# A change to a kernel

A Trainium2 kernel in Tile for eight cores. Each change is traced through the code before it is run; then its result is given, and at the end why.

## The inputs

From the reference program:

~~~python
kernel_name = 'mk_seq_preln_d2_jaxref_r4_a160ed'
~~~

The reference program's inputs, by name, type and shape, before any split over the cores:

~~~text
L0_attn_x: bfloat16 [2, 2048, 256]
L0_attn_Wqkv: bfloat16 [768, 256]
L0_attn_Wproj: bfloat16 [256, 256]
L0_attn_bproj: bfloat16 [256]
L0_ffn_gate_w: bfloat16 [8, 256]
L0_ffn_w1: bfloat16 [8, 256, 256]
L0_ffn_w3: bfloat16 [8, 256, 256]
L0_ffn_w2: bfloat16 [8, 256, 256]
L1_attn_Wq: bfloat16 [256, 256]
L1_attn_Wk: bfloat16 [256, 256]
L1_attn_Wv: bfloat16 [256, 256]
L1_attn_Wo: bfloat16 [256, 256]
L1_ffn_centroid: bfloat16 [8, 256]
L1_ffn_Wg: bfloat16 [8, 256, 684]
L1_ffn_bg: bfloat16 [8, 684]
L1_ffn_W1: bfloat16 [8, 256, 684]
L1_ffn_b1: bfloat16 [8, 684]
L1_ffn_W2: bfloat16 [8, 684, 256]
L1_ffn_b2: bfloat16 [8, 256]
~~~

## The kernel

This version passes the check below. Parts that the changes do not touch are left out, as marked.

~~~python
import math
import ml_dtypes
import numpy as np
from concourse import mybir
BF = mybir.dt.bfloat16
F32 = mybir.dt.float32
U32 = mybir.dt.uint32
AF = mybir.ActivationFunctionType
OP = mybir.AluOpType
AX = mybir.AxisListType
ALL = [list(range(8))]
CORES = ("core_a", "core_b", "hbm")
def input_shard_spec():
    return {
        "L0_attn_x": (None, CORES, None),
        "L0_ffn_w1": (CORES, None, None),
        "L0_ffn_w3": (CORES, None, None),
        "L0_ffn_w2": (CORES, None, None),
        "L1_attn_Wq": (CORES, None),
        "L1_attn_Wk": (CORES, None),
        "L1_attn_Wv": (CORES, None),
        "L1_attn_Wo": (CORES, None),
    }
def _consts():
# ... lines 25 to 34 left out
    iota = np.tile(np.arange(8.0)[None, :], (128, 1))
# ... lines 36 to 40 left out
def kernel(tc, ins, outs):
    nc = tc.nc
    V, S, G, T, Y = nc.vector, nc.scalar, nc.gpsimd, nc.tensor, nc.sync
# ... lines 44 to 48 left out
    with ExitStack() as es:
        cp = es.enter_context(tc.sbuf_pool(name="const", bufs=1))
        sp = es.enter_context(tc.sbuf_pool(name="small", bufs=3))
# ... lines 52 to 55 left out
        ET = mybir.EngineType
        es.enter_context(tc.manual_schedule(engines={ET.PE, ET.Activation, ET.DVE, ET.Pool}))
        rot = [0]
        def pm(shape, dt, name):
            rot[0] = (rot[0] + 1) % 3
            return px(shape, dt, name) if rot[0] == 2 else pg(shape, dt, name)
        def pg(shape, dt, name):
            return pp.tile(shape, dt, name=name, tag="gu", bufs=2)
        def px(shape, dt, name):
            return pp.tile(shape, dt, name=name, tag="x", bufs=1)
        def psc(shape, dt, name):
            return pp.tile(shape, dt, name=name, tag="sc", bufs=2)
        xin = l0.tile([128, 4, 256], BF, name="xin")
        Y.dma_start(out=xin[:], in_=ins["L0_attn_x"].rearrange("b (i p) d -> p (b i) d", p=128))
        cb = cp.tile([128, 264], BF, name="cb")
        S.dma_start(out=cb[:], in_=cb_d[:, :])
        rows = l0.tile([1, 256], BF, name="rows")
        S.dma_start(out=rows[:], in_=ins["L0_attn_bproj"][:].rearrange("(o d) -> o d", o=1))
        wl = l0.tile([128, 3, 2, 256], BF, name="wl")
        wqkv = l0.tile([128, 6, 256], BF, name="wqkv", tag="wqkv")
        cf = cp.tile([128, cf_np.shape[1]], F32, name="cf")
# ... lines 77 to 81 left out
        wa = l0.tile([128, 256], BF, name="wa")
        for m, nm in enumerate(("Wq", "Wk", "Wv", "Wo")):
            Y.dma_start(out=wa[32 * m:32 * m + 32, :], in_=ins["L1_attn_" + nm][:, :])
        wpr = l0.tile([128, 2, 256], BF, name="wpr")
        Y.dma_start(out=wpr[:], in_=ins["L0_attn_Wproj"].rearrange("(c p) d -> p c d", p=128))
        gc = cp.tile([16, 256], BF, name="gc")
        Y.dma_start(out=gc[0:8, :], in_=ins["L0_ffn_gate_w"][:, :])
        Y.dma_start(out=gc[8:16, :], in_=ins["L1_ffn_centroid"][:, :])
        brow = cp.tile([128, 128], BF, name="brow")
# ... lines 91 to 94 left out
        b2r = cp.tile([8, 256], BF, name="b2r")
# ... lines 96 to 102 left out
        iota8 = cf[:, 13:21]
        eneg, epos, ee = cf[:, 21:25], cf[:, 25:29], cf[:, 29:33]
        id16 = cf[0:16, 33:49]
        onesf = cf[:, 49:177]
        onesb = cp.tile([1, 128], BF, name="onesb")
        V.memset(onesb[:], 1.0)
        vext = l0.tile([128, 4, 2, 129], BF, name="vext")
        V.memset(vext[:, :, :, 128:129], 1.0)
        vmes, kmes, kall, vall = [], [], [], []
        for b in range(2):
            vmes.append(cp.tile([128, 2, 16, 17], BF, name=f"vme{b}"))
            kmes.append(cp.tile([128, 2, 256], BF, name=f"kme{b}"))
            kall.append(cp.tile([128, 8, 512], BF, name=f"ka{b}"))
            vall.append(cp.tile([128, 8, 544], BF, name=f"va{b}"))
            V.memset(vmes[b][:, :, :, 16:17], 1.0)
        wg = cp.tile([128, 2, 43 * 128], BF, name="wg")
        wu = cp.tile([128, 2, 43 * 128], BF, name="wu")
        def load_gu():
            for c in range(2):
                for w, nm in ((wg, "L1_ffn_Wg"), (wu, "L1_ffn_W1")):
                    for h in range(2):
                        Y.dma_start(out=w[:, c, h * 2736:(h + 1) * 2736].rearrange("p (e h) -> p e h", e=4),
                                    in_=ins[nm][4 * h:4 * h + 4, c * 128:(c + 1) * 128, :].rearrange("e p h -> p e h"))
        span = [(684 * e // 128, (684 * e + 683) // 128) for e in range(8)]
        need = [b // 4 for _, b in span]
        last_q = (43 - 1) // 4
        x1 = cp.tile([128, 4, 256], F32, name="x1")
        x2 = cp.tile([128, 4, 256], F32, name="x2")
        neglead, lead1 = cf[:, 181:182], cf[:, 182:183]
        EPS = 1e-6
        def ln(src, n, tag):
            st = sp.tile([128, n, 6], F32, name="st", tag="st" + tag)
            mv = sp.tile([128, n, 2], F32, name="mv", tag="mv" + tag)
            for t in range(n):
                V.bn_stats(st[:, t], src(t))
            for t in range(n):
                V.bn_aggr(mv[:, t], st[:, t])
            rs = sp.tile([128, n], F32, name="rs", tag="rs" + tag)
            ve = sp.tile([128, n], F32, name="ve", tag="ve" + tag)
            V.tensor_scalar(ve[:], mv[:, :, 1], 1e-5, None, op0=OP.add)
            G.tensor_tensor(rs[:], ve[:], eneg[:, :n], op=OP.pow)
            return mv, rs
        def pw(src, expo, n, tag):
            o = sp.tile([128, n], F32, name="pw", tag="pw" + tag)
            G.tensor_tensor(o[:], src, expo[:, :n], op=OP.pow)
            return o
        def top2(lg, tag):
            m8 = sp.tile([128, 8], F32, name="m8", tag="m8" + tag)
            i8 = sp.tile([128, 8], U32, name="i8", tag="i8" + tag)
            f8 = sp.tile([128, 2], F32, name="f8", tag="f8" + tag)
            V.max(m8[:], lg)
            V.max_index(i8[:], m8[:], lg)
            V.tensor_copy(f8[:], i8[:, 0:2])
            return m8, f8
        def weights(dst, f8, th, half):
            w01 = sp.tile([128, 2], F32, name="w01", tag="w01")
            V.tensor_scalar(w01[:, 0:1], th[:], 0.5 * half, 0.5 * half, op0=OP.mult, op1=OP.add)
            V.tensor_scalar(w01[:, 1:2], th[:], -0.5 * half, 0.5 * half, op0=OP.mult, op1=OP.add)
            t1 = sp.tile([128, 8], F32, name="t1", tag="t1")
            t2 = sp.tile([128, 8], F32, name="t2", tag="t2")
            V.tensor_scalar(t1[:], iota8, f8[:, 0:1], w01[:, 0:1], op0=OP.is_equal, op1=OP.mult)
            V.tensor_scalar(t2[:], iota8, f8[:, 1:2], w01[:, 1:2], op0=OP.is_equal, op1=OP.mult)
            V.tensor_add(dst, t1[:], t2[:])
        def bcast(dst, src):
            with tc.collective(replica_groups=ALL, shared_outs=[dst[:]], sems=1) as cc:
                (r0,) = cc.sems
                n = cc.remote_dma_broadcast_einops(dst[:], src, remote_sem=r0, repeat="R p f -> S p R f")
                cc.wait_inc(r0, n, acquire=[dst[:]])
        wqkvT = l0.tile([128, 2, 768], BF, name="wqkvT")
        xnT = l0.tile([128, 2, 512], BF, name="xnT")
        wmA = l0.tile([128, 1024], BF, name="wmA")
        wmB = l0.tile([128, 768], BF, name="wmB")
        wallA = cp.tile([128, 8, 1024], BF, name="wallA", tag="wallA")
        wallB = cp.tile([128, 8, 768], BF, name="wallB", tag="wallB")
        mv, rs = ln(lambda t: xin[:, t], 4, "a")
        tpw = pm([128, 2, 2, 2, 128], BF, "tpw")
        for k in range(2):
            for c in range(2):
                for e in range(2):
# ... lines 182 to 184 left out
        xn = l0.tile([128, 4, 256], BF, name="xn")
        for t in range(4):
            V.tensor_scalar(xn[:, t], xin[:, t], mv[:, t, 0:1], rs[:, t:t + 1], op0=OP.subtract, op1=OP.mult)
        tps = []
        for c in range(2):
# ... lines 190 to 201 left out
        phk = l0.tile([128, 4, 256], BF, name="phk")
        kvs = l0.tile([128, 4, 17], F32, name="kvs")
        kva = l0.tile([128, 8, 68], F32, name="kva")
# ... lines 205 to 212 left out
        for b in range(2):
            kvp = kvps[b]
            ek = l0.tile([128, 2, 256], BF, name="ek", bufs=2)
            S.activation(ek[:], kvp[:, :, 0:256], AF.Exp)
            S.copy(vext[:, 2 * b:2 * b + 2, :, 0:128], kvp[:, :, 256:512].rearrange("p i (g m) -> p i g m", g=2))
            V.tensor_scalar(ek[:], ek[:], 1.0, None, op0=OP.min)
            V.scalar_tensor_tensor(phk[:, 2 * b:2 * b + 2], kvp[:, :, 0:256], 0.0, ek[:], op0=OP.max, op1=OP.add)
        qT = l0.tile([128, 2, 512], BF, name="qT")
        qp = psc([128, 2, 512], F32, "qp")
        kps = []
        for b in range(2):
# ... lines 224 to 228 left out
            km = l0.tile([128, 2, 8, 16], BF, name="km", bufs=2)
            V.tensor_mul(km[:], kp[:, :, 0:128].rearrange("p g (h m) -> p g h m", h=8), mask8.unsqueeze(1).unsqueeze(3).to_broadcast([128, 2, 8, 16]))
            V.tensor_reduce(kvs[:, 2 * b:2 * b + 2, 0:16], km[:].rearrange("p g h m -> p g m h"), axis=AX.X, op=OP.add)
            V.tensor_copy(kvs[:, 2 * b:2 * b + 2, 16:17], kp[:, :, 128:129])
        bcast(kva, kvs[:].rearrange("p a b -> p (a b)"))
# ... lines 234 to 238 left out
        bbs = l0.tile([128, 256], BF, name="bbs")
# ... lines 240 to 242 left out
        eq = l0.tile([128, 2, 512], BF, name="eq", tag="wqkv")
        S.activation(eq[:], qp[:], AF.Exp)
        V.tensor_scalar(eq[:], eq[:], 1.0, None, op0=OP.min)
        V.scalar_tensor_tensor(qT[:], qp[:], 0.0, eq[:], op0=OP.max, op1=OP.add)
        tpw = pm([128, 2, 2, 128], BF, "tpw2")
        for c in range(2):
# ... lines 249 to 256 left out
        wprT = l0.tile([128, 2, 256], BF, name="wprT")
# ... lines 258 to 262 left out
        gcT = cp.tile([128, 2, 16], BF, name="gcT")
# ... lines 264 to 267 left out
        kvr = l0.tile([128, 4, 17], F32, name="kvr")
        V.tensor_reduce(kvr[:].rearrange("p a b -> p (a b)"), kva[:].rearrange("p r f -> p f r"), axis=AX.X, op=OP.add)
        kvbd = l0.tile([128, 4, 8, 17], BF, name="kvbd")
        for b in range(2):
            V.tensor_mul(kvbd[:, 2 * b:2 * b + 2], kvr[:, 2 * b:2 * b + 2].unsqueeze(2).to_broadcast([128, 2, 8, 17]),
                         mask8.unsqueeze(1).unsqueeze(3).to_broadcast([128, 2, 8, 17]))
        def out0(b):
# ... lines 275 to 281 left out
            den = sp.tile([128, 2, 16], F32, name="den")
            V.tensor_scalar(den[:], o17[:, :, :, 16], 1e-6, None, op0=OP.add)
            V.reciprocal(den[:], den[:])
            oa = l0.tile([128, 2, 16, 16], BF, name="oa", bufs=2)
# ... lines 286 to 292 left out
            oT = l0.tile([128, 2, 2, 128], BF, name="oT", bufs=2)
# ... lines 294 to 301 left out
        we0 = cp.tile([128, 4, 8], F32, name="we0")
        x2Ts = {}
        def moe0_head(b):
            mv, rs = ln(lambda t: x1[:, 2 * b + t], 2, "b")
            yield
            xms = []
            for i in range(2):
                xm = wp.tile([128, 256], BF, name="xm", bufs=2)
                xms.append(xm)
                V.tensor_scalar(xm[:], x1[:, 2 * b + i], mv[:, i, 0:1], rs[:, i:i + 1], op0=OP.subtract, op1=OP.mult)
            yield
            x2T = wp.tile([128, 2, 256], BF, name="x2T", bufs=2)
# ... lines 314 to 320 left out
        def moe0_route(b):
# ... lines 322 to 328 left out
            m8 = sp.tile([128, 2, 8], F32, name="rm8")
            i8 = sp.tile([128, 2, 8], U32, name="ri8")
            f8 = sp.tile([128, 2, 2], F32, name="rf8")
            dif = sp.tile([128, 2], F32, name="rdif")
            for i in range(2):
                V.max(m8[:, i], lp[:, i])
            for i in range(2):
                V.max_index(i8[:, i], m8[:, i], lp[:, i])
            V.tensor_sub(dif[:], m8[:, :, 0], m8[:, :, 1])
            V.tensor_copy(f8[:], i8[:, :, 0:2])
            yield
            th = sp.tile([128, 2], F32, name="rth")
            S.activation(th[:], dif[:], AF.Tanh, scale=0.5)
            yield
            w = sp.tile([128, 2, 2], F32, name="rw")
            V.tensor_scalar(w[:, 0], th[:], 0.5 * half, 0.5 * half, op0=OP.mult, op1=OP.add)
            V.tensor_scalar(w[:, 1], th[:], -0.5 * half, 0.5 * half, op0=OP.mult, op1=OP.add)
            tk = sp.tile([128, 2, 2, 8], F32, name="rtk")
            for k in range(2):
# ... lines 348 to 351 left out
        def moe0_gu(b, e):
            x2T = x2Ts[b]
            gu = psc([128, 2, 2, 256], F32, "gu")
            for k in range(2):
                for f in range(2):
                    for c in range(2):
                        T.matmul(gu[:, k, f], wallA[:, e, k * 512 + c * 256 + f * 128:k * 512 + c * 256 + f * 128 + 128], x2T[:, c], start=(c == 0), stop=(c == 1))
            sg = l0.tile([128, 2, 256], BF, name="sg", bufs=2)
            S.activation(sg[:], gu[:, 0], AF.Silu)
            hh = wp.tile([128, 2, 256], BF, name="hh", bufs=2)
            V.tensor_mul(hh[:], sg[:], gu[:, 1])
            return hh
        def moe0_dn(b, e, hh, alloc):
# ... lines 365 to 368 left out
            if alloc is pm and (b == 1 or e < 6):
                ys = l0.tile([128, 2, 256], BF, name="ys", bufs=2)
# ... lines 371 to 374 left out
            for i in range(2):
                t = 2 * b + i
                V.scalar_tensor_tensor(x1[:, t], dp[:, i], we0[:, t, e:e + 1], x1[:, t], op0=OP.mult, op1=OP.add)
        EARLY = 3
        def moe0_late(b):
            x2T = x2Ts[b]
            prev = None
            for e in range(EARLY, 8):
                gu = []
                for k in range(2):
                    gp = pg([128, 2, 256], F32, "g0")
                    for f in range(2):
                        for c in range(2):
                            T.matmul(gp[:, f], wallA[:, e, k * 512 + c * 256 + f * 128:k * 512 + c * 256 + f * 128 + 128], x2T[:, c], start=(c == 0), stop=(c == 1))
                    gu.append(gp)
                    if k == 0:
                        th = wp.tile([128, 2, 256], BF, name="th0", bufs=2)
                        S.activation(th[:], gp[:], AF.Tanh, scale=0.5)
                        yield
                ga = wp.tile([128, 2, 256], BF, name="ga0", bufs=2)
                V.scalar_tensor_tensor(ga[:], th[:], 1.0, gu[0][:], op0=OP.add, op1=OP.mult)
                hh = wp.tile([128, 2, 256], BF, name="hh", bufs=2)
                V.scalar_tensor_tensor(hh[:], ga[:], 0.5, gu[1][:], op0=OP.mult, op1=OP.mult)
                if prev is not None:
                    moe0_dn(b, e - 1, prev, px)
                prev = hh
                yield
            yield
            moe0_dn(b, 7, prev, px)
            yield
        waT = cp.tile([128, 2, 4, 256], BF, name="waT")
        qpad = cp.tile([128, 2, 2, 4, 256], BF, name="qpad")
        qss = []
        qwait = [False]
        def prep(b):
            st = sp.tile([128, 2, 6], F32, name="pst")
            mv = sp.tile([128, 2, 2], F32, name="pmv")
            for i in range(2):
                V.bn_stats(st[:, i], x1[:, 2 * b + i])
            for i in range(2):
                V.bn_aggr(mv[:, i], st[:, i])
            rs = sp.tile([128, 2], F32, name="prs")
            V.tensor_scalar(rs[:], mv[:, :, 1], 1e-5, None, op0=OP.add)
            G.tensor_tensor(rs[:], rs[:], eneg[:, :2], op=OP.pow)
            yield
            yield
            spt = wp.tile([128, 2, 256], F32, name="spt", bufs=1)
            ss = sp.tile([128, 2], F32, name="ss")
            sqj = wp.tile([128, 256], BF, name="sqj", bufs=1)
            for i in range(2):
                V.tensor_scalar(spt[:, i], x1[:, 2 * b + i], mv[:, i, 0:1], rs[:, i:i + 1], op0=OP.subtract, op1=OP.mult)
                V.tensor_scalar(spt[:, i], spt[:, i], -8.0, 8.0, op0=OP.max, op1=OP.min)
                if b == 0:
                    S.activation(sqj[:, 1:256], spt[:, i, 1:256], AF.Square, accum_out=ss[:, i:i + 1])
                else:
                    V.scalar_tensor_tensor(sqj[:, 1:256], spt[:, i, 1:256], 1.0, spt[:, i, 1:256], op0=OP.mult, op1=OP.mult, accum_out=ss[:, i:i + 1])
            yield
            rt3 = sp.tile([128, 3, 2], F32, name="rt3")
            V.tensor_scalar(rt3[:, 0], ss[:], 1.0, EPS, op0=OP.add, op1=OP.add)
            V.tensor_scalar(rt3[:, 1], ss[:], EPS, 2.0 * EPS + EPS * EPS, op0=OP.add, op1=OP.max)
            V.tensor_scalar(rt3[:, 2], ss[:], EPS, None, op0=OP.max)
            G.tensor_tensor(rt3[:], rt3[:], epos[:, 0:2].unsqueeze(1).to_broadcast([128, 3, 2]), op=OP.pow)
            yield
            yield
            yield
            z = sp.tile([128, 2], F32, name="z")
            w_ = sp.tile([128, 2], F32, name="w_")
            V.tensor_scalar(z[:], rt3[:, 0], 1.0 + EPS, None, op0=OP.max)
            V.tensor_add(w_[:], z[:], rt3[:, 1])
            lnw = sp.tile([128, 2], F32, name="lnw")
            d0 = sp.tile([128, 2], F32, name="d0")
            dn = sp.tile([128, 2], F32, name="dn")
            V.tensor_sub(d0[:], rt3[:, 0], z[:])
            V.tensor_scalar(dn[:], rt3[:, 2], EPS, None, op0=OP.add)
            V.reciprocal(dn[:], dn[:])
            yield
            yield
            S.activation(lnw[:], w_[:], AF.Ln)
            yield
            fv = sp.tile([128, 2], F32, name="fv")
            V.scalar_tensor_tensor(fv[:], lnw[:], 0.001, dn[:], op0=OP.max, op1=OP.mult)
            vb = wp.tile([128, 2, 256], BF, name="vb")
# ... lines 457 to 460 left out
            vT = wp.tile([128, 2, 256], BF, name="vT")
# ... lines 462 to 467 left out
            def projmm(which):
                pr = pm([128, 2, 256], F32, "pr")
                for g in range(2):
                    for c in range(2):
                        T.matmul(pr[:, g], waT[:, c, which, g * 128:(g + 1) * 128], vT[:, c], start=(c == 0), stop=(c == 1))
                return pr
            def proj(which, pr=None):
                cl = wp.tile([128, 2, 256], BF, name="cl", bufs=2)
                pr = pr or projmm(which)
                V.tensor_scalar(cl[:], pr[:], lo5, hi5, op0=OP.max, op1=OP.min)
                sq = wp.tile([128, 2, 256], BF, name="sq", bufs=2)
                V.tensor_mul(sq[:], cl[:], cl[:])
                return cl, sq
            def lead(sq, alloc=pm):
                sm = alloc([128, 2, 256], F32, "sm")
                T.matmul(sm[:].rearrange("p g t -> p (g t)"), bsum, sq[:].rearrange("p g t -> p (g t)"), start=True, stop=True)
                x0 = wp.tile([128, 2, 256], BF, name="x0", bufs=2)
                S.activation(x0[:], sm[:], AF.Sqrt, bias=xb1)
                return x0
            def vproj():
                vp = pm([128, 2, 256], F32, "vp")
                for i in range(2):
                    for c in range(2):
                        T.matmul(vp[:, i], vT[:, c, i * 128:(i + 1) * 128], waT[:, c, 2], start=(c == 0), stop=(c == 1))
                return vp
            def kfin(x0):
                V.scalar_tensor_tensor(kmes[b][:], x0[:], neglead, clk[:], op0=OP.mult, op1=OP.add)
                bcast(kall[b], kmes[b][:].rearrange("p a b -> p (a b)"))
            def vfin(vp, cpy):
                cpy(vmes[b][:, :, :, 0:16], vp[:].rearrange("p i (h m) -> p i h m", h=16))
                bcast(vall[b], vmes[b][:].rearrange("p a b c -> p (a b c)"))
            qs = wp.tile([128, 2, 256], BF, name="qs", bufs=2)
            qss.append(qs)
            if b == 0:
# ... lines 502 to 508 left out
                vfin(vp, S.copy)
                V.scalar_tensor_tensor(qs[:], x0q[:], lead1, clq[:], op0=OP.mult, op1=OP.add)
                for p_ in range(4):
                    if p_ % 2:
                        S.mul(qpad[:, b, :, p_], qs[:], par[p_])
                    else:
                        V.tensor_scalar(qpad[:, b, :, p_], qs[:], par[p_], None, op0=OP.mult)
                return
            xe = wp.tile([128, 2, 2, 8, 16], BF, name="xe", bufs=1)
            V.memset(xe[:], 0.0)
            def roots(sq, sign):
# ... lines 520 to 524 left out
                sr = sp.tile([128, 32], F32, name="sr")
                V.tensor_scalar(sr[:], sm[:].rearrange("p a b c -> p (a b c)"), 1.0 + EPS, None, op0=OP.add)
                yield
                for k in range(4):
                    G.tensor_tensor(sr[:, 8 * k:8 * k + 8], sr[:, 8 * k:8 * k + 8], epos[:, 0:1].to_broadcast([128, 8]), op=OP.pow)
                    yield
                    if sign > 0:
# ... lines 532 to 557 left out
            yield
            for p_ in range(4):
                V.tensor_scalar(qpad[:, b, :, p_], qs[:], par[p_], None, op0=OP.mult)
            yield
        def drain(it):
            for _ in it:
                pass
        def chain(*its):
            for it in its:
                yield from it
        bcol = cp.tile([128, 2, 43], BF, name="bcol")
        bcolf = cp.tile([128, 2, 43], F32, name="bcolf")
        csqb = cp.tile([128, 8], F32, name="csqb")
        def late_consts():
# ... lines 572 to 578 left out
            csq = sp.tile([16, 1], F32, name="csq")
            cj = wp.tile([16, 256], BF, name="cj")
            V.scalar_tensor_tensor(cj[:], gc[:], 1.0, gc[:], op0=OP.mult, op1=OP.mult, accum_out=csq[:])
            cdg = sp.tile([16, 16], F32, name="cdg")
# ... lines 583 to 589 left out
        def idle(n):
            for _ in range(n):
                yield
        def wat_copies():
            wat = wallB[:, :, 512:768].rearrange("p r (c m e) -> p c m r e", c=2, m=4)
            for c in range(2):
                for m in range(4):
                    G.tensor_copy(waT[:, c, m].rearrange("p (r e) -> p r e", r=8), wat[:, c, m])
                yield
        o0, o1, h0 = out0(0), out0(1), moe0_head(0)
        h1 = moe0_head(1)
        for it in (o0, o1, o0, o0, o1, o0, o1, h0, o1, h0, h0, h1):
            next(it)
        drain(wat_copies())
        r0 = moe0_route(0)
        next(r0)
        next(r0)
        hp = moe0_gu(0, 0)
        side = chain(idle(2), h1, moe0_route(1))
        for e in range(1, 8):
# ... lines 610 to 612 left out
            hp = hn
            next(side, None)
        moe0_dn(0, 7, hp, pm)
        drain(side)
# ... lines 617 to 627 left out
        def load_wd():
            for h, es_ in enumerate(((0, 1, 3, 4), (2, 5, 6, 7))):
                n = sum(span[e][1] - span[e][0] + 1 for e in es_)
                wd = cp.tile([128, n, 256], BF, name=f"wd{h}", tag=("wallB", "wallA")[h])
                base, edges = 0, set()
                for e in es_:
                    j0, j1 = span[e]
                    wds[e] = (wd, base)
                    if 684 * e > 128 * j0:
                        edges.add(base)
                    edges.add(base + j1 - j0)
                    base += j1 - j0 + 1
                for k in sorted(edges):
# ... lines 641 to 655 left out
        def gate_gu():
            V.memset(wg[:, :, 5472:5504], 0.0)
            V.memset(wu[:, :, 5472:5504], 0.0)
            for w in (wg, wu):
                for c in range(2):
                    for h in range(2):
                        V.tensor_copy(w[0:1, c, h * 2736:h * 2736 + 1], vall[0][0:1, 0, 0:1])
            load_gu()
        cond = []
        def flag():
            mx = sp.tile([128, 2, 2], F32, name="mx")
            for b in range(2):
                V.tensor_reduce(mx[:, 0, b:b + 1], kmes[b][:].rearrange("p a b -> p (a b)"), axis=AX.X, op=OP.min)
                yield from idle(4)
                V.tensor_reduce(mx[:, 1, b:b + 1], qss[b][:].rearrange("p a b -> p (a b)"), axis=AX.X, op=OP.max)
                yield from idle(4)
            m2 = sp.tile([128, 2], F32, name="m2")
            V.tensor_reduce(m2[:, 0:1], mx[:, 0], axis=AX.X, op=OP.min)
            V.tensor_reduce(m2[:, 1:2], mx[:, 1], axis=AX.X, op=OP.max)
            fl = cp.tile([128, 8, 2], F32, name="fl")
# ... lines 676 to 678 left out
            fm = sp.tile([128, 2], BF, name="fm")
            V.tensor_reduce(fm[:, 0:1], fl[:, :, 0], axis=AX.X, op=OP.min)
            V.tensor_reduce(fm[:, 1:2], fl[:, :, 1], axis=AX.X, op=OP.max)
            yield
# ... lines 683 to 685 left out
            f2_ = sp.tile([1, 2], F32, name="f2_")
            V.tensor_reduce(f2_[:, 0:1], ft[:, 0], axis=AX.X, op=OP.min)
            V.tensor_reduce(f2_[:, 1:2], ft[:, 1], axis=AX.X, op=OP.max)
            V.tensor_scalar(f2_[:, 0:1], f2_[:, 0:1], -1.0, f2_[:, 1:2], op0=OP.mult, op1=OP.mult)
            V.tensor_scalar(f2_[:, 0:1], f2_[:, 0:1], 80.0, None, op0=OP.is_gt)
            bad = cp.tile([1, 1], mybir.dt.int32, name="bad")
# ... lines 692 to 698 left out
        def emit_scores(s):
            blk, g, r, c = steps[s]
            b, i = blk // 2, blk % 2
            kk = kall[b][:].rearrange("p r (g t) -> p r g t", g=2)
            sc = psc([128, 2, 4, 128], F32, "scr")
            for j in range(2):
                T.matmul(sc[:, j], kk[64 * j:64 * j + 64, r, g, c * 128:(c + 1) * 128],
                         qpad[64 * j:64 * j + 64, b, g, :, i * 128:(i + 1) * 128], start=True, stop=True)
            scs[s] = sc
        def emit_exp(s):
            pt = wq.tile([128, 2, 4, 128], BF, name="pt", bufs=3 + 2)
            S.activation(pt[:].rearrange("p a b c -> p (a b c)"), scs.pop(s)[:].rearrange("p a b c -> p (a b c)"), AF.Exp, scale=0.25)
            pts[s] = pt
        def emit_av(s):
# ... lines 713 to 715 left out
            if first:
                avs[blk] = pp.tile([128, 16, 17], F32, name="av", tag="av", bufs=1)
            av = avs[blk]
            vv = vall[blk // 2][:].rearrange("p r (c h m) -> p r c h m", c=2, h=16)
            pt = pts.pop(s)
            for j in range(2):
                for p_ in range(4):
                    h = 8 * g + 4 * j + p_
                    T.matmul(av[:, h], pt[:, j, p_], vv[:, r, c, h], start=first, stop=(r == 7 and c == 1), skip_group_check=True)
                    first = False
            if last:
                rec = sp.tile([128, 16], F32, name="rec")
                V.reciprocal(rec[:], av[:, :, 16])
                o_sb = wq.tile([128, 16, 16], BF, name="o_sb")
                V.tensor_mul(o_sb[:], av[:, :, 0:16], rec[:].unsqueeze(2).to_broadcast([128, 16, 16]))
                osb[blk] = o_sb
        info = {}
        def pro(t, gap=1, last=False):
            o_sb = osb[t]
            of = o_sb[:].rearrange("p h m -> p (h m)")
            tp = px([128, 2, 128], BF, "tpo2")
            for c in range(2):
                T.transpose(tp[:, c], of[:, c * 128:(c + 1) * 128], ident)
            oT = wq.tile([128, 2, 128], BF, name="oT2", bufs=1)
            V.tensor_copy(oT[:], tp[:])
            yield
            o2 = px([128, 256], F32, "o2")
            for c in range(2):
                T.matmul(o2[:], oT[:, c], waT[:, c, 3], start=(c == 0), stop=(c == 1))
            o2s = wq.tile([128, 256], F32, name="o2s", bufs=1)
            V.tensor_copy(o2s[:], o2[:])
            junk = wq.tile([128, 256], F32, name="junk", bufs=1)
            n2 = sp.tile([128, 1], F32, name="n2")
            V.scalar_tensor_tensor(junk[:, 1:256], o2s[:, 1:256], 1.0, o2s[:, 1:256], op0=OP.mult, op1=OP.mult, accum_out=n2[:])
            V.tensor_scalar(n2[:], n2[:], EPS, None, op0=OP.add)
            vn = pw(n2[:], epos, 1, "vn")
            yield
            yield from idle(gap)
            V.tensor_scalar(vn[:], vn[:], 5.0, None, op0=OP.min)
            ex = sp.tile([128, 1], F32, name="ex")
            G.tensor_tensor(ex[:], ee[:, 0:1], vn[:], op=OP.pow)
            ri = sp.tile([128, 2], F32, name="ri")
            V.tensor_scalar(ri[:, 1:2], vn[:], 2.0, 2.0 * EPS, op0=OP.mult, op1=OP.add)
            V.reciprocal(ri[:, 1:2], ri[:, 1:2])
            yield
            V.reciprocal(ri[:, 0:1], ex[:])
            sh = sp.tile([128, 1], F32, name="sh")
            V.tensor_scalar(sh[:], ex[:], ri[:, 0:1], ri[:, 1:2], op0=OP.subtract, op1=OP.mult)
            V.tensor_scalar(o2s[:], o2s[:], sh[:], 8.0, op0=OP.mult, op1=OP.min)
            V.tensor_scalar(o2s[:], o2s[:], -8.0, None, op0=OP.max)
            s2 = sp.tile([128, 1], F32, name="s2")
            V.scalar_tensor_tensor(junk[:, 1:256], o2s[:, 1:256], 1.0, o2s[:, 1:256], op0=OP.mult, op1=OP.mult, accum_out=s2[:])
            V.tensor_scalar(s2[:], s2[:], 1.0, EPS, op0=OP.add, op1=OP.add)
            o20 = pw(s2[:], epos, 1, "o20")
            V.tensor_add(x2[:, t, 1:256], o2s[:, 1:256], x1[:, t, 1:256])
            yield
            yield from idle(gap)
            V.tensor_add(x2[:, t, 0:1], o20[:], x1[:, t, 0:1])
            mv, rs = ln(lambda _: x2[:, t], 1, "d")
            yield
            yield from idle(gap)
            xm = wq.tile([128, 256], BF, name="xm2", bufs=1)
            V.tensor_scalar(xm[:], x2[:, t], mv[:, 0, 0:1], rs[:, 0:1], op0=OP.subtract, op1=OP.mult)
            yield
            tp = px([128, 2, 128], BF, "tpm2")
            for c in range(2):
                T.transpose(tp[:, c], xm[:, c * 128:(c + 1) * 128], ident)
            x3T = wq.tile([128, 2, 128], BF, name="x3T")
            V.tensor_copy(x3T[:], tp[:])
            x3h = x3T
            if not last:
                x3h = wq.tile([128, 2, 128], BF, name="x3h")
                V.tensor_scalar(x3h[:], tp[:], 0.5, None, op0=OP.mult)
            xf = wq.tile([128, 256], F32, name="xf2", bufs=1)
            V.tensor_scalar(xf[:], x2[:, t], mv[:, 0, 0:1], rs[:, 0:1], op0=OP.subtract, op1=OP.mult)
            xsq = sp.tile([128, 1], F32, name="xsq")
            V.scalar_tensor_tensor(junk[:], xf[:], 1.0, xf[:], op0=OP.mult, op1=OP.mult, accum_out=xsq[:])
            we = sp.tile([128, 8], F32, name="we1")
            info[t] = (x3h, x3T, we, 1.0 if last else 2.0)
            yield
            lp = px([128, 8], F32, "lp2")
            for c in range(2):
                T.matmul(lp[:], x3T[:, c], gcT[:, c, 8:16], start=(c == 0), stop=(c == 1))
            d2 = sp.tile([128, 8], F32, name="d2")
            V.scalar_tensor_tensor(d2[:], lp[:], -2.0, csqb[:], op0=OP.mult, op1=OP.add)
            V.tensor_scalar(d2[:], d2[:], xsq[:], 1e-12, op0=OP.add, op1=OP.max)
            m8, f8 = top2(d2[:], "d")
            ds = pw(m8[:, 0:2], epos, 2, "ds")
            yield
            yield
            dif = sp.tile([128, 1], F32, name="dif2")
            V.tensor_sub(dif[:], ds[:, 0:1], ds[:, 1:2])
            yield
            th = sp.tile([128, 1], F32, name="th")
            S.activation(th[:], dif[:], AF.Tanh, scale=0.5)
            yield
            weights(we[:], f8, th, 1.0)
            web = sp.tile([128, 8], BF, name="web")
            V.tensor_copy(web[:], we[:])
            yield
            wtp = px([8, 128], BF, "wtp")
            T.transpose(wtp[:], web[:], ident)
            weT = sp.tile([8, 128], BF, name="weT")
            V.tensor_copy(weT[:], wtp[:])
            yield
            bp = px([128, 256], F32, "bp")
            T.matmul(bp[:], weT[:], b2r[:], start=True, stop=True)
            V.tensor_add(x2[:, t], bp[:], x2[:, t])
            yield
        def chunks(q):
            return range(4 * q, min(4 * q + 4, 43))
        def gmm(dst, w, q, xT):
            for k, j in enumerate(chunks(q)):
                for c in range(2):
                    T.matmul(dst[:, k], w[:, c, 128 * j:128 * j + 128], xT[:, c], start=(c == 0), stop=(c == 1))
        def pav(shape, dt, name):
            return pp.tile(shape, dt, name=name, tag="av", bufs=1)
        def down_mm(e, st, alloc):
            dp = alloc([128, 256], F32, "dp1")
            wd, base = wds[e]
            j0, j1 = span[e]
            for j in range(j0, j1 + 1):
                T.matmul(dp[:], st[j // 4][:, j % 4], wd[:, base + j - j0], start=(j == j0), stop=(j == j1))
            return dp
        def down_add(t, e, dp):
            we = info[t][2]
            if e == 7:
                yms[t] = wq.tile([128, 256], BF, name="ym")
            V.scalar_tensor_tensor(yms[t][:] if e == 7 else x2[:, t], dp[:], we[:, e:e + 1], x2[:, t], op0=OP.mult, op1=OP.add)
        yms = {}
        def store(t):
            ym = yms[t]
            ya = wq.tile([128, 8, 256], BF, name="ya", bufs=1)
            bcast(ya, ym[:])
            ob = out[t // 2].rearrange("(r i p) d -> i p r d", r=8, i=2)
            Y.dma_start(out=ob[t % 2], in_=ya[:])
        f2 = "p a b -> p (a b)"
        use_act = [False]
        def moe1(t):
            x3h, x3T, we, _ = info[t]
            raw, st = {}, {}
            def gate(q, mul):
                gb, th, ub = raw.pop(q)
                n = len(chunks(q))
                ga = wq.tile([128, 4, 128], BF, name="ga1")
                V.scalar_tensor_tensor(ga[:, :n].rearrange(f2), th[:, :n].rearrange(f2), 1.0, gb[:, :n].rearrange(f2), op0=OP.add, op1=OP.mult)
                hh = wq.tile([128, 4, 128], BF, name="hh1", bufs=5)
                mul(hh[:, :n], ga[:, :n], ub[:, :n])
                st[q] = hh
            for h in range(2 * last_q + 6):
                q = h // 2
                if q <= last_q:
                    n, j = len(chunks(q)), 4 * q
                if h % 2 == 0:
                    if use_act[0] and q <= last_q:
                        gate(q - 1, V.tensor_mul)
                        yield from moe1_tail(t, q, st)
                        return
                    if q <= last_q:
                        gp = pg([128, 4, 128], F32, "gp1")
                        gmm(gp, wg, q, x3h)
                        gb = wq.tile([128, 4, 128], BF, name="gb1")
                        V.tensor_add(gb[:, :n], gp[:, :n], bcol[:, 0, j:j + n].unsqueeze(2).to_broadcast([128, n, 128]))
                    if 1 <= q <= last_q + 1:
                        gate(q - 1, G.tensor_mul)
                elif q <= last_q:
                    up = pg([128, 4, 128], F32, "up1")
                    gmm(up, wu, q, x3T)
                    ub = wq.tile([128, 4, 128], BF, name="ub1")
                    V.tensor_add(ub[:, :n], up[:, :n], bcol[:, 1, j:j + n].unsqueeze(2).to_broadcast([128, n, 128]))
                    th = wq.tile([128, 4, 128], BF, name="th1")
                    S.activation(th[:, :n], gb[:, :n], AF.Tanh)
                    raw[q] = (gb, th, ub)
                for e in range(8):
                    if 2 * need[e] + 5 == h:
                        down_add(t, e, down_mm(e, st, px))
                yield
            store(t)
            yield
        rot3 = [0]
        held, adds = [], []
        def flush():
            while adds:
                down_add(*adds.pop())
            while held:
                st, p_, u_, sgs = held.pop()
                if not isinstance(sgs, list):
                    n = len(chunks(p_))
                    hh = wq.tile([128, 4, 128], BF, name="hh1", bufs=5)
                    V.tensor_mul(hh[:, :n], sgs[:, :n], u_[:, :n])
                    st[p_] = hh
                    continue
                hh = wq.tile([128, 4, 128], BF, name="hh2", bufs=6)
                for k, j in enumerate(chunks(p_)):
                    V.scalar_tensor_tensor(hh[:, k], u_[:, k], bcolf[:, 1, j:j + 1], sgs[k][:], op0=OP.add, op1=OP.mult)
                st[p_] = hh
        def moe1_tail(t, q0=0, st=None):
            x3h, x3T, we, gs = info[t]
            st = {} if st is None else st
            todo = [e for e in range(8) if need[e] + 3 > q0]
            for q in range(q0, last_q + 3):
                nxt = None
                if q <= last_q:
                    rot3[0] += 1
                    if rot3[0] % 3 == 0:
                        g_, u_ = pg([128, 4, 128], F32, "gt1")[:], pg([128, 4, 128], F32, "ut1")[:]
                    else:
                        gu = psc([128, 2, 4, 128], F32, "gu1")
                        g_, u_ = gu[:, 0], gu[:, 1]
                    gmm(g_, wg, q, x3h)
                    gmm(u_, wu, q, x3T)
                    if t == 2 and q0:
                        sg = wq.tile([128, 4, 128], BF, name="sg4", tag="th1")
                        ub = wq.tile([128, 4, 128], BF, name="ub4", tag="ub1")
                        for k, j in enumerate(chunks(q)):
                            S.activation(sg[:, k], g_[:, k], AF.Silu, bias=bcolf[:, 0, j:j + 1], scale=gs)
                        for k, j in enumerate(chunks(q)):
                            S.activation(ub[:, k], u_[:, k], AF.Identity, bias=bcolf[:, 1, j:j + 1])
                        nxt = (st, q, ub, sg)
                    sgs = []
                    for k, j in enumerate(chunks(q) if nxt is None else ()):
                        sg = wq.tile([128, 128], BF, name="sg1", tag=("th1", "gb1", "ub1", "ga1")[k])
                        S.activation(sg[:], g_[:, k], AF.Silu, bias=bcolf[:, 0, j:j + 1], scale=gs)
                        sgs.append(sg)
                    nxt = nxt or (st, q, u_, sgs)
                flush()
                if nxt:
                    held.append(nxt)
                while todo and need[todo[0]] + 2 <= q:
                    while adds:
                        down_add(*adds.pop())
                    e = todo.pop(0)
                    adds.append((t, e, down_mm(e, st, pav)))
                yield
            flush()
            store(t)
            yield
        N = len(steps)
        sideA = chain(moe0_late(1), prep(1), flag())
        sideB = chain(load_wd(), late_consts())
        pros, moes = [], []
        emit_scores(0)
        for s in range(N):
            if s + 1 < N:
                emit_scores(s + 1)
            emit_exp(s)
            if s == 4:
                gate_gu()
            if s >= 2 and not (qwait[0] and s < 48):
                next(sideA, None)
            if s >= 20:
                next(sideB, None)
            if s >= 32 and s % 32 == 3 + 1:
                t = s // 32 - 1
                pros.append((t, pro(t)))
            for t, p in pros:
                next(p, None)
                if t in info and len(moes) <= t:
                    moes.append(moe1(t))
            if s % (8 if s < 64 else 4):
                for m in moes:
                    if next(m, 0) != 0:
                        break
            if s >= 3:
                emit_av(s - 3)
        for s in range(N - 3, N):
            emit_av(s)
        use_act[0] = True
        rest = chain(*moes)
        p = pro(3, 0, True)
        next(rest, None)
        npro = 0
        while 3 not in info:
            next(p)
            npro += 1
            if npro <= 4:
                next(rest, None)
        next(p)
        pace = [2, 2, 1, 1]
        for q, _ in enumerate(moe1_tail(3)):
            for _ in range(pace[q] if q < 4 else 1):
                next(p, None)
            next(rest, None)
        drain(p)
        drain(rest)
        drain(sideA)
        wqs.close()
        def exact(t):
            b, i = t // 2, t % 2
            kk = kall[b][:].rearrange("p r (g t) -> p r g t", g=2)
            mx = wq.tile([128, 16, 4], F32, name="mxs")
            mq = wq.tile([128, 16], BF, name="mq")
            for h in range(16):
                g, j, p_ = h // 8, h % 8 // 4, h % 4
                for u in range(4):
                    sm = psc([128, 2, 256], F32, "smx")
                    T.matmul(sm[:], qpad[64 * j:64 * j + 64, b, g, p_, i * 128:(i + 1) * 128], kk[64 * j:64 * j + 64, 2 * u:2 * u + 2, g, :], start=True, stop=True)
                    V.tensor_reduce(mx[:, h, u:u + 1], sm[:].rearrange("p a b -> p (a b)"), axis=AX.X, op=OP.max)
            V.tensor_reduce(mq[:], mx[:], axis=AX.X, op=OP.max)
            tp = px([16, 128], BF, "tpmq")
            T.transpose(tp[:], mq[:], ident)
            nm = wq.tile([16, 16, 128], BF, name="nm")
            V.tensor_mul(nm[:], tp[:].unsqueeze(1).to_broadcast([16, 16, 128]), id16.unsqueeze(2).to_broadcast([16, 16, 128]))
            mb = wq.tile([128, 16, 128], BF, name="mb")
            for u in range(4):
                mp = pg([128, 4, 128], F32, "mp")
# ... lines 1022 to 1031 left out
        with tc.If(cond[0] != 0):
            with tc.sbuf_pool(name="work2", bufs=1) as wq:
                on16 = wq.tile([16, 128], BF, name="on16")
# ... lines 1035 to 1039 left out
~~~

## The check

Each version is built for the chip and then run in the instruction-level simulator with its race detector on. The run must end, and the outputs must be finite and agree with the reference within bounds. A version can fail by a data race, a semaphore race, a deadlock, NaN or inf, wrong values, a read of memory that it has not written, or a refusal by the build. The simulator fills memory that was never written with NaN and refuses most reads of bytes that still belong to an earlier tile. Tile gives a tile its slot at its first write; tiles of one tag take their slots in the order in which the code first writes them, while other ready work may be reordered; a deadlock over slots is found when the kernel is built. The race detector takes semaphore waits and drains, with what follows from them, as order. Queue order serves between TensorE's matmuls and transposes, except in the row-tile case below; on another engine it does not order a compute instruction's write after an earlier compute instruction's read, whatever the distance. It also counts as data races, when nothing orders them, two engines on one PSUM bank and 32-partition quadrant, reads included; two matmuls from different row tiles of one tiling mode into one bank and quadrant; and two Pool instructions in which different Q7 cores both read or both write the same 16 partitions, the cores being counted from each operand's start partition. A wait on an engine's compute instruction covers its earlier compute instructions. Most reads of SBUF or PSUM bytes last written under another tensor's name are refused, padding included.

## Change 1, to the kernel above

~~~diff
--- before.py
+++ after.py
@@ -138,13 +138,11 @@
             for t in range(n):
                 V.bn_aggr(mv[:, t], st[:, t])
             rs = sp.tile([128, n], F32, name="rs", tag="rs" + tag)
-            ve = sp.tile([128, n], F32, name="ve", tag="ve" + tag)
-            V.tensor_scalar(ve[:], mv[:, :, 1], 1e-5, None, op0=OP.add)
-            G.tensor_tensor(rs[:], ve[:], eneg[:, :n], op=OP.pow)
+            G.tensor_scalar(rs[:], mv[:, :, 1], 1e-5, -0.5, op0=OP.add, op1=OP.pow)
             return mv, rs
-        def pw(src, expo, n, tag):
+        def pw(src, n, tag, plus):
             o = sp.tile([128, n], F32, name="pw", tag="pw" + tag)
-            G.tensor_tensor(o[:], src, expo[:, :n], op=OP.pow)
+            G.tensor_scalar(o[:], src, plus, 0.5, op0=OP.add, op1=OP.pow)
             return o
         def top2(lg, tag):
             m8 = sp.tile([128, 8], F32, name="m8", tag="m8" + tag)
@@ -414,8 +412,7 @@
             for i in range(2):
                 V.bn_aggr(mv[:, i], st[:, i])
             rs = sp.tile([128, 2], F32, name="prs")
-            V.tensor_scalar(rs[:], mv[:, :, 1], 1e-5, None, op0=OP.add)
-            G.tensor_tensor(rs[:], rs[:], eneg[:, :2], op=OP.pow)
+            G.tensor_scalar(rs[:], mv[:, :, 1], 1e-5, -0.5, op0=OP.add, op1=OP.pow)
             yield
             yield
             spt = wp.tile([128, 2, 256], F32, name="spt", bufs=1)
@@ -747,13 +744,12 @@
             junk = wq.tile([128, 256], F32, name="junk", bufs=1)
             n2 = sp.tile([128, 1], F32, name="n2")
             V.scalar_tensor_tensor(junk[:, 1:256], o2s[:, 1:256], 1.0, o2s[:, 1:256], op0=OP.mult, op1=OP.mult, accum_out=n2[:])
-            V.tensor_scalar(n2[:], n2[:], EPS, None, op0=OP.add)
-            vn = pw(n2[:], epos, 1, "vn")
-            yield
-            yield from idle(gap)
-            V.tensor_scalar(vn[:], vn[:], 5.0, None, op0=OP.min)
+            V.tensor_scalar(n2[:], n2[:], EPS, 25.0, op0=OP.add, op1=OP.min)
+            vn = pw(n2[:], 1, "vn", 0.0)
             ex = sp.tile([128, 1], F32, name="ex")
             G.tensor_tensor(ex[:], ee[:, 0:1], vn[:], op=OP.pow)
+            yield
+            yield from idle(gap)
             ri = sp.tile([128, 2], F32, name="ri")
             V.tensor_scalar(ri[:, 1:2], vn[:], 2.0, 2.0 * EPS, op0=OP.mult, op1=OP.add)
             V.reciprocal(ri[:, 1:2], ri[:, 1:2])
@@ -765,8 +761,7 @@
             V.tensor_scalar(o2s[:], o2s[:], -8.0, None, op0=OP.max)
             s2 = sp.tile([128, 1], F32, name="s2")
             V.scalar_tensor_tensor(junk[:, 1:256], o2s[:, 1:256], 1.0, o2s[:, 1:256], op0=OP.mult, op1=OP.mult, accum_out=s2[:])
-            V.tensor_scalar(s2[:], s2[:], 1.0, EPS, op0=OP.add, op1=OP.add)
-            o20 = pw(s2[:], epos, 1, "o20")
+            o20 = pw(s2[:], 1, "o20", 1.0 + EPS)
             V.tensor_add(x2[:, t, 1:256], o2s[:, 1:256], x1[:, t, 1:256])
             yield
             yield from idle(gap)
@@ -800,7 +795,7 @@
             V.scalar_tensor_tensor(d2[:], lp[:], -2.0, csqb[:], op0=OP.mult, op1=OP.add)
             V.tensor_scalar(d2[:], d2[:], xsq[:], 1e-12, op0=OP.add, op1=OP.max)
             m8, f8 = top2(d2[:], "d")
-            ds = pw(m8[:, 0:2], epos, 2, "ds")
+            ds = pw(m8[:, 0:2], 2, "ds", 0.0)
             yield
             yield
             dif = sp.tile([128, 1], F32, name="dif2")
@@ -894,11 +889,11 @@
             yield
         rot3 = [0]
         held, adds = [], []
-        def flush():
+        def flush(keep=0):
             while adds:
                 down_add(*adds.pop())
-            while held:
-                st, p_, u_, sgs = held.pop()
+            while len(held) > keep:
+                st, p_, u_, sgs = held.pop(0)
                 if not isinstance(sgs, list):
                     n = len(chunks(p_))
                     hh = wq.tile([128, 4, 128], BF, name="hh1", bufs=5)
@@ -912,8 +907,9 @@
         def moe1_tail(t, q0=0, st=None):
             x3h, x3T, we, gs = info[t]
             st = {} if st is None else st
-            todo = [e for e in range(8) if need[e] + 3 > q0]
-            for q in range(q0, last_q + 3):
+            rest_of = q0 > 0
+            todo = [e for e in range(8) if 2 * need[e] + 5 >= 2 * q0]
+            for q in range(q0, last_q + (4 if rest_of else 3)):
                 nxt = None
                 if q <= last_q:
                     rot3[0] += 1
@@ -924,7 +920,8 @@
                         g_, u_ = gu[:, 0], gu[:, 1]
                     gmm(g_, wg, q, x3h)
                     gmm(u_, wu, q, x3T)
-                    if t == 2 and q0:
+                    if rest_of:
+                        flush(1)
                         sg = wq.tile([128, 4, 128], BF, name="sg4", tag="th1")
                         ub = wq.tile([128, 4, 128], BF, name="ub4", tag="ub1")
                         for k, j in enumerate(chunks(q)):
@@ -938,10 +935,10 @@
                         S.activation(sg[:], g_[:, k], AF.Silu, bias=bcolf[:, 0, j:j + 1], scale=gs)
                         sgs.append(sg)
                     nxt = nxt or (st, q, u_, sgs)
-                flush()
+                flush(0 if nxt is None or not rest_of else 1)
                 if nxt:
                     held.append(nxt)
-                while todo and need[todo[0]] + 2 <= q:
+                while todo and need[todo[0]] + (3 if rest_of else 2) <= q:
                     while adds:
                         down_add(*adds.pop())
                     e = todo.pop(0)
@@ -984,7 +981,8 @@
         rest = chain(*moes)
         p = pro(3, 0, True)
         next(rest, None)
-        npro = 0
+        next(p)
+        npro = 1
         while 3 not in info:
             next(p)
             npro += 1
~~~

### Trace

1. The diff in order.
- `ln`: `ve` and its V add go; one `G.tensor_scalar` (add 1e-5, pow -0.5) reads `mv[:, :, 1]` and writes `rs`.
- `pw`: loses `expo`, gains `plus`; one `G.tensor_scalar`, add then pow 0.5.
- `prep`: the same fusion into `prs`.
- `pro`: clamp moves onto `n2` (EPS, 25.0); the `ex` pow moves before the yield; `o20` takes `1.0 + EPS` as `plus`; `ds` takes 0.0.
- `flush(keep)`: pops from the front and leaves `keep` entries.
- `moe1_tail`: `rest_of`, a new `todo` test, one more trip, flush(1), down matmuls at `need + 3`. Tags th1, ub1, hh1, av, sc, gu.
- Driver: one `next(p)` before the loop, `npro = 1`.

2. Legality of the new Pool operands. `mv`, `n2`, `s2`, `m8` and `rs` are F32 tiles of `sp`, an SBUF pool, so no PSUM operand reaches Pool, which the Trainium skill's PSUM page forbids. The scalars are immediates. Pow on Pool already runs in the retained `G.tensor_tensor(rt3...)`; the skill does not state the two-op form on Pool separately. All operands start at partition 0, so each Q7 core stays on its own 16 partitions.

3. Does each Pool read have a writer? `mv` is filled by `V.bn_aggr` for every t < n; `n2` and `s2` by `accum_out`, the former then rewritten by the clamp; `m8` by `V.max`. All precede the Pool op under the same name. The V-to-G dependency that the removed V sums carried now runs straight from the producer.

4. `ex` after `vn`: formerly V's min stood between two Pool ops; now Pool writes `vn` and Pool reads it next. The Trainium skill's GPSIMD page says consecutive Pool instructions are no barrier between cores, and that a core starts the next after its share. Here core k wrote and reads partitions 16k to 16k+15, on a tracked tile whose RAW edge is visible in the code. It is not a cross-core access.

5. Values. Old: min(sqrt(n2+EPS), 5). New: sqrt(min(n2+EPS, 25)), equal. `o20`: sqrt(s2 + 1 + EPS) by one rounded constant. `ds`: pow(x+0, 0.5). `rs`: pow(var+1e-5, -0.5). Printed callers of `pw` all have the new arguments; out0 and roots are partly left out, and nothing can be said of them.

6. Generator yields. `pro` keeps its count; the yield and idle(gap) move below `ex`. For t=3 with gap 0, `info[3]` is set on the seventh `next(p)`. The driver calls once, then loops with npro 2 to 7; `next(rest)` runs at npro 2, 3, 4, plus one before: four trips instead of five. `osb[3]` exists since the last emit_av precedes.

7. Spans. need = 1,2,4,5,6,8,9,10; first quads = 0,1,2,4,5,6,8,9; last_q = 10. New `todo`: 2·need+5 >= 2·q0. The left side is odd, so this equals need+3 > q0, the old test. moe1 has done exactly those e with 2·need+5 < 2·q0. No e is skipped or repeated.

8. Solo trips of the rest tail, taking q0 = 6 as an example. Trip 6: held [6]. Trip 7: flush(1) keeps 6, held [6,7]; e2 (need 4) reads st 2,3,4, which moe1 made. Trip 8: flush(1) pops 6, held [7,8]; e3 reads st 4,5. Generally flush(1) at trip q leaves only q-1, so st[q-2] exists, and need+3 <= q asks at most st[q-3]. Last: trip 11 has nxt None, so flush(0) produces st[10]; e5 at 11, e6 at 12, e7 at 13, which `last_q + 4` includes. The final flush adds e7 before `store`.

9. Do five hh1 slots suffice with the later down matmuls? Last readers: st1 at e1 trip 5, st2 and st3 at e2 trip 7, st4 at e3 trip 8, st5 at e4 trip 9. hh1[7] needs st2's slot and is written at the earliest by tail(3)'s flush after trip 7. hh1[8] needs st3 (trip 7), hh1[9] st4 (trip 8), hh1[10] st5 (trip 9). Each release precedes the write in code.

10. `held` and `adds` are shared with tail(3): can its entry be lost or late? Tail(3) trip 0 flushes 7 and 8 and appends A. Rest trip 9: flush(1) keeps A; held [A, 9]. Tail(3) trip 1 pops A, then 9, with front order. Each entry carries its own `st`, so the results go to the right dictionary. Tail(3) still gets st[q-1] in trip q; e0 at trip 3 reads st 0,1. Its `we` is written by `p` during trip 1's pace, before the first down_add at trip 4.

11. Slots of th1/ub1 while A is held longer. In tail(3) trip 1, A's th1 tile and sg4(9) are unread when the new `sg1` is written; the default bufs of wq are not printed. With two slots ACT must hold for A's DVE read, which the code places later in flush(). Does that read depend on the held ACT instruction? DVE ahead of it has down_adds whose matmuls were issued in trip 9, and p's `dif`; A's read needs A's own sg and u_. Nothing needs the new sg1 or anything after it, so ACT resumes. The same holds in trip 0 for sg4(7), whose hh1 slot was freed by e2.

12. PSUM: A's `u_` also stays longer. rot3 for trips 6,7,8, A, 9, C is 1,2,0,1,2,0: A and 9 use the two sc slots, C uses gu. Rest entries are emptied by ACT (both `sg` and `ub`), so they hold no bank past the trip. Were C to wait on A's bank, A's DVE read needs no later matmul; hh2[i] reuses slot i-6, and the tightest, hh2[8], needs st2, read at trip 6. No cycle.

13. av has one buffer: each `down_mm` is preceded by `while adds`, and flush drains adds at any keep. Adds to x2 keep the order of e, with e=7 last into `ym`.

14. Weighing. No fault was found. The riskiest new access is the reuse of th1 and ub1 while two entries are held across the two tails; it closes at `while len(held) > keep:` with tail(3)'s full flush, whose DVE reads depend on earlier work only. The two-op Pool form and the left-out callers remain small risks. The forecast is a pass.

Verdict before the run: it passes the check (chance of passing: 84 in 100).

### Result

The version was refused by the build.

~~~text
AssertionError: tensor_scalar on nc.gpsimd: op0=add and op1=pow must each be one of bypass, add, subtract, mult, max, min, is_equal, is_gt, is_ge, is_le, is_lt, the Pool engine's TENSOR_SCALAR op set (neuron-cc: NCC_IXCG966 "Instruction engine check failed (Pool)"; a bit-vector op pair is a Vector-engine-only form there, NCC_IBIR766). not_equal and the bit-vector ops run on nc.vector.tensor_scalar; divide, pow, mod and abs_max on neither engine's tensor_scalar
~~~

## Trying a fix

The build refuses a `tensor_scalar` on `nc.gpsimd` with `op0=add` and `op1=pow`: `pow` is outside the Pool engine's listed set, and the message adds that neither engine's `tensor_scalar` takes it. Change 1 wrote this form at three places: in `ln`, first built for `xin`, in `pw`, and in `prep`. Moving the whole instruction to `V` would therefore not help. Each power has to stay a `G.tensor_tensor` with an exponent tile, `eneg` or `epos`, the form the passing kernel uses, and each sum has to be formed before it. A zero `plus` needs no instruction; `s2` needs one add of `1.0 + EPS`. The sums go on `V`, as before the change. `pw` takes its exponent again; the clamp at 25.0, the early `ex` and the new tail order stay.

~~~diff
--- before.py
+++ after.py
@@ -139,9 +139,11 @@
                 V.bn_aggr(mv[:, t], st[:, t])
             rs = sp.tile([128, n], F32, name="rs", tag="rs" + tag)
-            G.tensor_scalar(rs[:], mv[:, :, 1], 1e-5, -0.5, op0=OP.add, op1=OP.pow)
+            ve = sp.tile([128, n], F32, name="ve", tag="ve" + tag)
+            V.tensor_scalar(ve[:], mv[:, :, 1], 1e-5, None, op0=OP.add)
+            G.tensor_tensor(rs[:], ve[:], eneg[:, :n], op=OP.pow)
             return mv, rs
-        def pw(src, n, tag, plus):
+        def pw(src, expo, n, tag):
             o = sp.tile([128, n], F32, name="pw", tag="pw" + tag)
-            G.tensor_scalar(o[:], src, plus, 0.5, op0=OP.add, op1=OP.pow)
+            G.tensor_tensor(o[:], src, expo[:, :n], op=OP.pow)
             return o
         def top2(lg, tag):
@@ -413,5 +415,6 @@
                 V.bn_aggr(mv[:, i], st[:, i])
             rs = sp.tile([128, 2], F32, name="prs")
-            G.tensor_scalar(rs[:], mv[:, :, 1], 1e-5, -0.5, op0=OP.add, op1=OP.pow)
+            V.tensor_scalar(rs[:], mv[:, :, 1], 1e-5, None, op0=OP.add)
+            G.tensor_tensor(rs[:], rs[:], eneg[:, :2], op=OP.pow)
             yield
             yield
@@ -746,5 +749,5 @@
             V.scalar_tensor_tensor(junk[:, 1:256], o2s[:, 1:256], 1.0, o2s[:, 1:256], op0=OP.mult, op1=OP.mult, accum_out=n2[:])
             V.tensor_scalar(n2[:], n2[:], EPS, 25.0, op0=OP.add, op1=OP.min)
-            vn = pw(n2[:], 1, "vn", 0.0)
+            vn = pw(n2[:], epos, 1, "vn")
             ex = sp.tile([128, 1], F32, name="ex")
             G.tensor_tensor(ex[:], ee[:, 0:1], vn[:], op=OP.pow)
@@ -762,5 +765,6 @@
             s2 = sp.tile([128, 1], F32, name="s2")
             V.scalar_tensor_tensor(junk[:, 1:256], o2s[:, 1:256], 1.0, o2s[:, 1:256], op0=OP.mult, op1=OP.mult, accum_out=s2[:])
-            o20 = pw(s2[:], 1, "o20", 1.0 + EPS)
+            V.tensor_scalar(s2[:], s2[:], 1.0 + EPS, None, op0=OP.add)
+            o20 = pw(s2[:], epos, 1, "o20")
             V.tensor_add(x2[:, t, 1:256], o2s[:, 1:256], x1[:, t, 1:256])
             yield
@@ -796,5 +800,5 @@
             V.tensor_scalar(d2[:], d2[:], xsq[:], 1e-12, op0=OP.add, op1=OP.max)
             m8, f8 = top2(d2[:], "d")
-            ds = pw(m8[:, 0:2], 2, "ds", 0.0)
+            ds = pw(m8[:, 0:2], epos, 2, "ds")
             yield
             yield
~~~

No Pool `tensor_scalar` is left in the printed lines, and each power has the form that passed before. The `ve` tile returns at its former size, so space is as in the passing kernel. The refusal came early, so the changed tail is still unbuilt: two held entries while `th1` and `ub1` are rewritten, and later readers of `hh1`. The order there seems free of a cycle, since the held entries' Vector reads need only earlier work. A pass is likely. Chance of passing: 83 in 100.

The patched version passed the check.

The pass confirms that the refusal is gone and that the changed `flush` and `moe1_tail` build and run clean; the patched version was not run on a chip. The patch cures the fault by putting each power back into a `G.tensor_tensor`. It gives up the fused add and power; the 25.0 clamp, the earlier `ex`, the single `1.0 + EPS` and the tail order stay. No other printed line needs mending, and no hunk was tested alone.

## Why change 1 failed

The deciding rule comes from the message: on Pool, both ops of a `tensor_scalar` must be in that instruction's own set, and `pow` is not. Before the change these lines were protected by a split: V formed the sum and `G.tensor_tensor` raised it against a constant exponent tile, a different instruction that accepts the op.

On a chip. The build refuses this version, so no program exists and nothing reaches a chip.

The trace in hindsight. Step 2 went wrong: "Pow on Pool already runs in the retained `G.tensor_tensor(rt3...)`". It carried the legality of `pow` from one instruction to another and then left the two-op form open, though whether Pool's `tensor_scalar` takes `pow` was exactly what it had to settle. The printed kernel held a warning: every printed `pow` before the change is a `G.tensor_tensor` with a constant tensor as one operand (`eneg` or `epos` as exponent, `ee` as base), even in `ln`, where the exponent is one constant and a V `tensor_scalar` stands just before it. No printed `tensor_scalar` used `pow`. That pattern is a hint and not the rule, which only the message states.

Step 14 kept "the two-op Pool form" as a small risk and ranked the `th1` and `ub1` reuse above it. The hunks that steps 7 to 13 cleared in `flush` and `moe1_tail` stay in the patched version, which passed. Two details there are off without changing their conclusions. With `q0` = 6, step 9's e1 runs in `moe1` at `h` = 9, so in quad 4 and not in trip 5. Step 10's first `down_add` for t=3 comes from the rest tail's flush right after tail(3)'s trip 3, since `adds` is shared; `we` is written before that too.

To carry over. When a change moves an ALU op such as `pow` from `tensor_tensor` to `tensor_scalar`, on Pool or on V, check it against that instruction's own op set on that engine, since the one form being accepted does not make the other legal.
